# A change to a kernel

A Trainium2 kernel in raw Bass. Each change is traced through the code before it is run; then its result is given, and at the end why.

## The inputs

From the reference program:

~~~python
kernel_name = 'mk_xattn_ffn_d2_seqx_r4_d4caa7'
~~~

The reference program's inputs, by name, type and shape:

~~~text
x: float32 [32, 112, 256]
ctx_1024: float32 [32, 375, 256]
L0_xattn_Wk: float32 [256, 256]
L0_xattn_Wv: float32 [256, 256]
L0_xattn_bv: float32 [256]
L0_xattn_Wq: float32 [256, 256]
L0_xattn_bq: float32 [256]
L0_xattn_Wo: float32 [256, 256]
L0_xattn_bo: float32 [256]
L0_ffn_gate_kernel: float32 [256, 16]
L0_ffn_gate_bias: float32 [16]
L0_ffn_w_gate: float32 [16, 256, 128]
L0_ffn_w_up: float32 [16, 256, 128]
L0_ffn_w_down: float32 [16, 128, 256]
L0_ffn_sw_gate: float32 [256, 256]
L0_ffn_sw_up: float32 [256, 256]
L0_ffn_sw_down: float32 [256, 256]
L1_xattn_Wq: float32 [256, 256]
L1_xattn_bq: float32 [256]
L1_xattn_Wk: float32 [256, 256]
L1_xattn_bk: float32 [256]
L1_xattn_Wv: float32 [256, 256]
L1_xattn_bv: float32 [256]
L1_xattn_Wo: float32 [256, 256]
L1_xattn_bo: float32 [256]
L1_ffn_ew: float32 [6, 3]
L1_ffn_act_w: float32 [6]
L1_ffn_We: float32 [20, 256, 256]
L1_ffn_be: float32 [20, 256]
L1_ffn_Wq: float32 [6, 256, 256]
L1_ffn_Wk: float32 [6, 256, 256]
L1_ffn_Wv: float32 [6, 256, 256]
L1_ffn_Wo: float32 [6, 256, 256]
L1_ffn_ln_g: float32 [256]
L1_ffn_ln_b: float32 [256]
~~~

## The kernel

This version passes the check below. Parts that the changes do not touch are left out, as marked.

~~~python
from contextlib import ExitStack
import concourse.bass as bass
import numpy as np
from concourse import mybir
ALU = mybir.AluOpType
ACT = mybir.ActivationFunctionType
AX = mybir.AxisListType.X
F32 = mybir.dt.float32
F32R = mybir.dt.float32r
BF16 = mybir.dt.bfloat16
I32 = mybir.dt.int32
P = 128
B, S, D = 32, 112, 256
SC = 375
NT, CT = 3, 125
NB = 4
T = NB * S
G = B // NB
DC = D // P
E, M = 16, 128
NG, GE = 4, 4
XH, XD = 16, 16
NODES, PREV = 6, 5
FH, FD = 8, 32
STRIPS = 4
L0_EPS, DAG_EPS = 1e-5, 1e-6
MASKED = -1e30
DAG = []
_at = 0
for _c in range(NODES):
    _n = min(_c + 1, PREV)
    DAG.append(((_c - 1, _at + _n - 1), (_c - _n, _at), (_c - _n + _n // 2, _at + _n // 2)))
    _at += _n
HB = NB // 2
TH = HB * S
WINDOWS = 2 * (NODES + 1)
LAST = WINDOWS
def window_sets(w):
    batches = range(w % 2 * HB, w % 2 * HB + HB)
# ... lines 40 to 46 left out
def steps(w):
    return len(SETS[w]) + lag(w)
def pieces(w):
    if w == 0:
# ... lines 51 to 58 stand in the diff
    if w < WINDOWS - 1:
        return {0: [("keys", w)], 2: [("out", w)], 3: [("edge", w)], 4: [("values", w), ("queries", w)],
# ... lines 61 to 67 stand in the diff
SHARED_KEYS = (1, 2)
ORDER = [piece for w in range(WINDOWS) for i in range(steps(w)) for piece in pieces(w).get(i, [])]
BANK_ORDER = [piece for piece in ORDER if piece[0] != "values_end"]
NODE_OUTS = [r for name, r in ORDER if name == "out" and r > 2]
def rows(ap):
    return ap.rearrange("(c p) n -> p c n", p=P)
def build(nc, a, out):
    with ExitStack() as ctx:
        def sb(name, shape, dt=F32):
            return ctx.enter_context(nc.sbuf_tensor(name, shape, dt))
        def sem(name):
            return ctx.enter_context(nc.semaphore(name))
        bank = [ctx.enter_context(nc.psum_tensor(f"bank{i}", [P, 512], F32)) for i in range(8)]
        x2_dram = nc.dram_tensor("x2_scratch", [B * S, D], F32, kind="Internal").ap()
        x_wq, x_wk, x_wv, x_wo = (sb(f"x_w{n}", [P, DC, D]) for n in "qkvo")
        f_kk = sb("f_kk", [P, NODES, DC, D])
        f_vv = sb("f_vv", [P, NODES, DC, D])
        with ExitStack() as phase1_only:
            def sb_r(name, shape):
                return phase1_only.enter_context(nc.sbuf_tensor(name, shape, F32R))
            w_gu = sb_r("w_gu", [P, 2, 2, DC, 2, M])
            w_dn = sb_r("w_dn", [P, 2, 2, D])
            xr = sb_r("xr", [P, DC, 2, T])
            inr = sb_r("inr", [P, 2, 2, T])
            combr = sb_r("combr", [E, 2, T])
            ident_e = sb_r("ident_e", [E, E])
        f_edge = sb("f_edge", [P, NODES, DC, D])
        f_wq = sb("f_wq", [P, NODES, DC, D])
        f_wo = sb("f_wo", [P, NODES, DC, D])
        ident = sb("ident", [P, P])
        causal = sb("causal", [S, S])
# ... lines 99 to 105 left out
        half_mask = sb("half_mask", [P, 2])
# ... lines 107 to 110 left out
        ewc = sb("ewc", [P, NODES, 3])
        actw = sb("actw", [P, NODES])
        be_in = sb("be_in", [P, 3, NODES, DC])
        be_q = sb("be_q", [P, NODES, DC])
        be_kv = sb("be_kv", [P, 2, NODES, DC])
        ARENA = 33800
        arena = sb("arena", [P, ARENA])
        at = [0]
        def cut(*shape):
            n = int(np.prod(shape))
            v = arena[:, at[0]:at[0] + n]
            at[0] += n
            assert at[0] <= ARENA, at[0]
            names = "abcd"[:len(shape)]
            if len(shape) == 1:
                return v
            return v.rearrange(f"p ({' '.join(names)}) -> p {' '.join(names)}", **dict(zip(names, shape)))
        score0 = cut(DC, D)
        value0 = cut(DC, D)
        gatek = cut(DC, E)
        w_gate = cut(E + 2, DC, M)
# ... lines 132 to 143 stand in the diff
        pr0 = cut(NB, SC)
        oT = cut(DC, T)
        pT0 = cut(2, NT * S)
        at[0] = shared_at
# ... lines 148 to 155 left out
        th, inter = cut(2, T), cut(2, T)
        h1, h2 = cut(2, T), cut(2, T)
        at[0] = 0
        yg, x3 = cut(NB, D), cut(NB, D)
        cT = cut(DC, T)
        node = [cut(DC, T) for _ in range(NODES + 1)]
        keys = cut(DC, NB, STRIPS, S)
        qhT = cut(2, DC, T)
        aT = cut(DC, T)
        vx = cut(2, NB, D)
# ... lines 166 to 169 left out
        ynT = cut(DC, T)
# ... lines 171 to 173 left out
        causal_h = cut(STRIPS * S // 2).bitcast(BF16)
        stats = sb("stats", [S, NB, 6])
        mv = sb("mv", [S, NB, 2])
        rs_v, rs_y, rs_t = sb("rs_v", [S, NB]), sb("rs_y", [S, NB]), sb("rs_t", [S, NB])
# ... lines 178 to 184 stand in the diff
        inputs_used = sem("inputs_used")
        vec = sem("vec")
        norm_ready = sem("norm_ready")
        turned = sem("turned")
        xnT_ready = sem("xnT_ready")
        q_ps, q_ready = sem("q_ps"), sem("q_ready")
        s_ps, max_ready = sem("s_ps"), sem("max_ready")
        exp_done = sem("exp_done")
        t_ps, t_copied = sem("t_ps"), sem("t_copied")
        o_ps, o_ready = sem("o_ps"), sem("o_ready")
        out_ps = sem("out_ps")
        bias_added = sem("bias_added")
        logit_ps, sig_ready = sem("logit_ps"), sem("sig_ready")
        comb_ready, combT_ps, combT_ready = sem("comb_ready"), sem("combT_ps"), sem("combT_ready")
        gu_ps, th_ready = sem("gu_ps"), sem("th_ready")
        gu_hi, gu_lo = sem("gu_hi"), sem("gu_lo")
        dn_hi, dn_lo = sem("dn_hi"), sem("dn_lo")
        in_hi, in_lo = sem("in_hi"), sem("in_lo")
        x_hi, x_lo = sem("x_hi"), sem("x_lo")
        h1_done, h2_done = sem("h1_done"), sem("h2_done")
        cb_ps, inter_ready, down_ps = sem("cb_ps"), sem("inter_ready"), sem("down_ps")
        k_ps, k_ready = sem("k_ps"), sem("k_ready")
        v_ps, v_ready = sem("v_ps"), sem("v_ready")
        k_shared = sem("k_shared")
        e_ps, e_ready = sem("e_ps"), sem("e_ready")
# ... lines 210 to 220 stand in the diff
        block = ctx.enter_context(nc.Block())
        PROJECTION_BANKS = (4, 5, 7)
        def projection_bank(name, r):
            return bank[PROJECTION_BANKS[BANK_ORDER.index((name, r)) % 3]]
        def nth(name, r, alone):
            return 1 if alone else [q for what, q in ORDER if what == name].index(r) + 1
        def nth_node(r, alone):
            return 1 if alone else NODE_OUTS.index(r) + 1
# ... lines 229 to 267 stand in the diff
            to_all(bias0[:], a["L0_xattn_bo"])
            to_all(bo1[:], a["L1_xattn_bo"])
            to_all(ln_g[:], a["L1_ffn_ln_g"])
            to_all(ln_b[:], a["L1_ffn_ln_b"])
            to_all(ewc[:].rearrange("p n k -> p (n k)"), a["L1_ffn_ew"].rearrange("n k -> (n k)"))
# ... lines 273 to 284 stand in the diff
                for b in range(NB):
                    sp.dma_start(ctxg[0:CT, b], a["ctx"][bass.ds((g * NB + b) * SC, SC), :].rearrange(
                        "(t p) d -> p t d", p=CT)).then_inc(loaded, 16)
                sp.dma_start(ctxT[:], a["ctxT"][:, bass.ds(g * NB * SC, NB * SC)].rearrange(
                    "(c p) s -> p c s", p=P)).then_inc(loaded, 16)
            def wait_stored():
                sp.wait_ge(stored, 16)
# ... lines 292 to 304 stand in the diff
                    sp.sem_inc(x_loaded, 16)
                else:
                    load_x(g + 1)
                if not first:
                    wait_stored()
                sp.sem_inc(x1_free, 1)
                if not last:
                    sp.wait_ge(inputs_used, 1)
                    load_context(g + 1)
                sp.wait_ge(bias_added, 1)
                sp.wait_ge(result, 2)
                sp.dma_start(x2_dram[bass.ds(g * T, T), :].rearrange("(b s) d -> s b d", s=S), x1[0:S]).then_inc(stored, 16)
                if not last:
                    sp.wait_ge(loaded, LOADS)
                    release()
            group1(0, True, False)
            with sp.Fori(1, G - 1) as g:
# ... lines 322 to 324 left out
            def load_group2(g):
                sp.dma_start(yg[0:S], x2_dram[bass.ds(g * T, T), :].rearrange("(b s) d -> s b d", s=S)).then_inc(loaded, 16)
                for c in range(DC):
# ... lines 328 to 344 stand in the diff
            def store_group2(g):
                sp.wait_ge(result, 1)
                sp.dma_start(out[bass.ds(g * T, T), :].rearrange("(b s) d -> s b d", s=S), yf[0:S]).then_inc(stored, 16)
                wait_stored()
            def group2(g, first, last):
                sp.wait_ge(inputs_used, 1)
                if last:
                    sp.sem_inc(loaded, LOADS2)
                else:
                    load_group2(g + 1)
                if first:
                    sp.wait_ge(result, 1)
                else:
                    store_group2(g - 1)
                for s, name in ((k_ready, "keys"), (v_ready, "values"), (q_ready, "queries")):
                    sp.wait_ge(s, nth(name, -1, False))
                sp.wait_ge(o_ready, WINDOWS)
                release()
            group2(0, True, False)
            with sp.Fori(1, G - 1) as g:
                group2(g, False, False)
            group2(G - 1, False, True)
            store_group2(G - 1)
# ... lines 368 to 376 stand in the diff
                    for c in range(DC):
                        last = mm(bank[i % 8][:, o * D:(o + 1) * D], lhsT[:, c, o * P:(o + 1) * P], rhs[:, c, :],
                                  start=(c == 0), stop=(c == DC - 1))
# ... lines 380 to 382 left out
            for o in range(DC):
                for c in range(DC):
                    mm(bank[i % 8][:, o:o + 1], wk0[:, c, o * P:(o + 1) * P], raw_bq0[:, c:c + 1],
                       start=(c == 0), stop=(c == DC - 1))
            for k in range(2 * NODES):
                for o in range(DC):
                    for c in range(DC):
                        last = mm(bank[i % 8][:, 2 + 2 * k + o:3 + 2 * k + o], wkv[:, k, c, o * P:(o + 1) * P],
                                  be_in[:, 1 + k // NODES, k % NODES, c:c + 1], start=(c == 0), stop=(c == DC - 1))
# ... lines 392 to 394 left out
            for c in range(DC):
                last = mm(bank[i % 8][0:S, 0:D], raw_bv0[:, c:c + 1].to_broadcast([P, S]), wo0[:, c, :],
                          start=(c == 0), stop=(c == DC - 1))
            last.then_inc(fused, 1)
            def go():
                pe.wait_ge(go_pe, 1)
                pe.sem_clear(go_pe)
            def project(bank0, w, xT, done):
                for o in range(DC):
                    for c in range(DC):
                        last = mm(bank[bank0 + o][:, 0:T], w[:, c, o * P:(o + 1) * P], xT[:, c, :],
                                  start=(c == 0), stop=(c == DC - 1))
                    last.then_inc(done, 1)
            def project_tokens(bank0, xT, w, done):
                for b in range(NB):
                    for c in range(DC):
                        last = mm(bank[bank0 + b // 2][0:S, (b % 2) * D:(b % 2 + 1) * D],
                                  xT[:, c, b * S:(b + 1) * S], w[:, c, :], start=(c == 0), stop=(c == DC - 1))
                    if b % 2:
# ... lines 414 to 420 stand in the diff
                last.then_inc(turned, 1)
# ... lines 422 to 428 stand in the diff
                    for c in range(DC):
                        last = mm(bank[4 + b][0:S, 0:SC], qT[:, c, b * S:(b + 1) * S],
                                  ctxT[:, c, b * SC:(b + 1) * SC], start=(c == 0), stop=(c == DC - 1))
                    last.then_inc(s_ps, 1)
                for i in range(NB + 1):
                    if i < NB:
# ... lines 435 to 437 left out
                        for t in range(NT):
                            last = nc.tensor.transpose(bank[i % 2][0:CT, t * S:(t + 1) * S],
                                                       pr0[0:S, i, t * CT:(t + 1) * CT], ident[0:S, 0:S])
# ... lines 441 to 451 left out
                next_queries(4)
                pe.wait_ge(q_ready, DC)
                for b in range(NB):
                    pe.wait_ge(norm_ready, NB + b + 1)
                    for c in range(DC):
                        last = nc.tensor.transpose(bank[c][:, b * S:(b + 1) * S], xn[0:S, b, c * P:(c + 1) * P],
                                                   ident[0:S, 0:S])
                last.then_inc(turned, 1)
                pe.wait_ge(xnT_ready, 2 * DC)
                for b in range(NB):
                    for c in range(DC):
                        last = mm(bank[2][0:S, b * E:(b + 1) * E], xnT[:, c, b * S:(b + 1) * S], gatek[:, c, :],
# ... lines 464 to 476 left out
                for k in range(E + 4):
                    if k < E + 2:
# ... lines 479 to 481 left out
                        for w, bk in ((0, 4), (1, 6)):
                            for c in range(DC):
                                for i, (hl, xhl) in enumerate(((0, 0), (0, 1), (1, 0))):
                                    last = mm(bank[bk + k % 2][:, 0:T], w_gu[:, k % 2, w, c, hl, :], xr[:, c, xhl, :],
# ... lines 486 to 510 left out
            def project_half(bk, w, xT, h, done):
# ... lines 512 to 515 left out
                last.then_inc(done, 1)
# ... lines 517 to 521 left out
            def piece(name, r, alone=False):
# ... lines 523 to 525 left out
                if name == "keys":
                    bk = next_bank(name, r, k_ready, n)
                    w, src = (x_wk, cT) if r <= 0 else (f_kk[:, c], node[DAG[c][1][0] + 1])
                    project_half(bk, w, src, h, k_ps)
                elif name in ("values", "values_end"):
# ... lines 531 to 535 left out
                    w, src = (x_wv, cT) if r <= 0 else (f_vv[:, c], node[DAG[c][2][0] + 1])
# ... lines 537 to 539 left out
                elif name == "turn":
                    bk = next_bank(name, r, xnT_ready, n)
                    for b in range(HB):
                        if r:
                            pe.wait_ge(norm_ready, (0 if alone else NORMS[r]) + b + 1)
# ... lines 545 to 548 left out
                elif name == "queries":
                    bk = next_bank(name, r, q_ready, n)
                    if r <= 0:
                        pe.wait_ge(xnT_ready, nth("turn", r, alone))
                        project_half(bk, x_wq, ynT, h, q_ps)
                    else:
                        pe.wait_ge(e_ready, nth("edge", r, alone))
                        project_half(bk, f_wq[:, c], node[c + 1], h, q_ps)
                elif name == "edge":
                    bk = next_bank(name, r, e_ready, n)
                    if r <= 2:
                        pe.wait_ge(xnT_ready, nth("turn", r, alone))
                    else:
                        pe.wait_ge(node_ready, nth_node(r, alone))
                    project_half(bk, f_edge[:, c], node[c], h, e_ps)
                elif name == "out":
                    if r < LAST:
                        pe.wait_ge(o_ready, r)
                    if r <= 2:
                        bk = next_bank(name, r, x3_ready, r)
                        for b in range(HB):
                            last = project_batch(bk, aT, x_wo, h, b)
                        last.then_inc(out_ps, 1)
                    else:
                        bk = next_bank(name, r, node_ready, nth_node(r, alone))
                        project_half(bk, f_wo[:, c - 1], aT, h, out_ps)
                elif name == "final":
# ... lines 576 to 578 left out
                    for b in range(HB):
                        for i in range(DC):
                            last = nc.tensor.transpose(bk[0:S, b * D + i * P:b * D + (i + 1) * P],
                                                       node[NODES][:, i, h * TH + b * S:h * TH + (b + 1) * S], ident[:, :])
                    last.then_inc(fin_ps, 1)
            def scores(w, n, c, b, par):
                if n >= 3:
                    pe.wait_ge(exp_done, n - 2)
                last = mm(bank[n % 3][0:S, 0:T], qhT[:, par, c, b * S:(b + 1) * S],
                          keys[:, c, b].rearrange("p j s -> p (j s)"), start=True, stop=(w >= 2))
                if w < 2:
                    last = mm(bank[n % 3][0:S, 0:T], ident_h[0:S],
                              causal_h[0:S], start=False, stop=True)
                last.then_inc(s_ps, 1)
            def turn_probs(n):
# ... lines 594 to 596 left out
                for j in range(STRIPS):
                    last = nc.tensor.transpose(bank[3][0:S, j * S:(j + 1) * S],
                                               pn[0:S, n % SLOTS, j * S:(j + 1) * S], ident[0:S, 0:S])
                last.then_inc(t_ps, 1)
            def weigh(w, n, c, b, par):
                pe.wait_ge(t_copied, n + 1)
                for j in range(STRIPS):
                    col = c * P + 32 * j
                    last = mm(bank[6][32 * j:32 * j + 32, c * TH + b % HB * S:c * TH + (b % HB + 1) * S],
                              vx[0:S, par, b, col:col + 32] if w < 2 else vv[0:S, b, col:col + 32],
# ... lines 607 to 624 stand in the diff
                        if w - 1 in SHARED_KEYS:
                            pe.wait_ge(k_shared, SHARED_KEYS.index(w - 1) + 1)
                    for i in range(steps(w)):
                        t, o = i - lag(w), i - lag(w) - 1
# ... lines 629 to 641 left out
                        for name, r in pieces(w).get(i, []):
# ... lines 643 to 645 left out
            go()
            readouts.clear()
            piece("final", LAST - 1, alone=True)
            piece("out", LAST, alone=True)
            piece("final", LAST, alone=True)
        @block.scalar
        def _(act):
            def go():
                act.wait_ge(go_act, 1)
                act.sem_clear(go_act)
            def take_turned(k, dst, bank0):
                act.wait_ge(turned, k + 1)
                for c in range(DC):
                    nc.scalar.activation(dst[:, c, :], bank[bank0 + c][:, 0:T], ACT.Identity).then_inc(xnT_ready, 1)
            def split_gu(k):
                for i, w in enumerate((w_gate, w_up)):
# ... lines 662 to 670 left out
            def take_next_queries():
                take_turned(0, xnT, 4)
                for o in range(DC):
                    act.wait_ge(q_ps, o + 1)
                    nc.scalar.activation(qT[:, o, :], bank[6 + o][:, 0:T], ACT.Identity,
                                         bias=bq0[:, o:o + 1]).then_inc(q_ready, 1)
            go()
            take_next_queries()
            with act.Fori(0, G):
                go()
# ... lines 681 to 687 left out
                for c in range(DC):
                    nc.scalar.activation(oT[:, c, :], bank[2 + c][:, 0:T], ACT.Identity).then_inc(o_ready, 1)
                take_next_queries()
                take_turned(1, xnT, 0)
                for c in range(DC):
                    nc.scalar.activation(xr[:, c, 0, :], bank[c][:, 0:T], ACT.Identity).then_inc(x_hi, 1)
# ... lines 694 to 696 left out
                for k in range(E + 2):
# ... lines 698 to 700 left out
                    nc.scalar.activation(th[:, k % 2, :], bank[4 + k % 2][:, 0:T], ACT.Tanh,
# ... lines 702 to 708 left out
                    nc.scalar.activation(w_dn[:, k % 2, 0, :], w_down[:, k], ACT.Identity).then_inc(dn_hi, 1)
                split_inter(E + 1)
            def take_keys(r, strips, alone=False):
                h, c = 1 - r % 2, (r - 1) // 2
                bk = projection_bank("keys", r)
                act.wait_ge(k_ps, nth("keys", r, alone))
                for j, o in [(j, o) for j in strips for o in range(DC)]:
                    p = slice(32 * j, 32 * j + 32)
                    last = nc.scalar.activation(
                        keys[p, o, h * HB:(h + 1) * HB, j, :], bk[p, o * TH:(o + 1) * TH].rearrange("p (b s) -> p b s", b=HB),
# ... lines 719 to 722 left out
            def take_values(r):
                h, c = 1 - r % 2, (r - 1) // 2
                act.wait_ge(v_ps, nth("values", r, False))
                nc.scalar.activation(vv[0:S, h * HB:(h + 1) * HB, :],
                                     projection_bank("values", r)[0:S, :].rearrange("p (b d) -> p b d", b=HB),
                                     ACT.Identity, scale=ewc[0:S, c, 2:3]).then_inc(v_ready, 1)
            def take_final(r):
                h = 1 - r % 2
                act.wait_ge(fin_ps, r - LAST + 2)
                nc.scalar.activation(yf[0:S, h * HB:(h + 1) * HB, :],
                                     projection_bank("final", r)[0:S, :].rearrange("p (b d) -> p b d", b=HB),
                                     ACT.Identity).then_inc(fin_ready, 1)
            def take_queries(r, alone=False):
                h = 1 - r % 2
                bk = projection_bank("queries", r)
                act.wait_ge(q_ps, nth("queries", r, alone))
                for o in range(DC):
                    for par in range(2):
                        last = nc.scalar.activation(qhT[:, par, o, h * TH:(h + 1) * TH], bk[:, o * TH:(o + 1) * TH],
                                                    ACT.Identity, scale=half_mask[:, par:par + 1],
# ... lines 743 to 748 stand in the diff
                go()
                for w in range(WINDOWS):
                    for i in range(steps(w) + 1):
                        if i < len(SETS[w]):
# ... lines 753 to 763 left out
                        due = pieces(w).get(0, []) if i == 2 else []
                        due = due + (pieces(w).get(i - 1, []) if i >= 2 else [])
                        for name, r in due:
                            if name == "keys" and r:
                                take_keys(r, range(2) if r in SHARED_KEYS else range(STRIPS))
                            elif name == "values_end" and r > 0:
# ... lines 770 to 772 left out
                            elif name == "queries" and r <= 0:
                                take_queries(r)
            go()
# ... lines 776 to 778 left out
        def _(dve):
# ... lines 780 to 785 left out
            def go():
                dve.wait_ge(go_dve, 1)
                dve.sem_clear(go_dve)
                chain[0] = normalized[0] = 0
            normalized = [0]
            def norm_stats(src, batches=None):
                n = src.shape[1]
                if normalized[0] and batches is None:
                    dve.wait_ge(norm_ready, normalized[0])
                for b in batches or range(n):
                    last = V.bn_stats(stats[:, b, :], src[0:S, b, :])
# ... lines 797 to 803 left out
            def norm_guess(eps, n):
                v, y = rs_v[:, 0:n], rs_y[:, 0:n]
                link(V.tensor_scalar(v, mv[:, 0:n, 1], eps, None, ALU.add))
                link(V.tensor_single_scalar(y.bitcast(I32), v.bitcast(I32), 1, ALU.arith_shift_right))
                link(V.tensor_scalar(y.bitcast(I32), y.bitcast(I32), -1.0, float(0x5F3759DF), ALU.mult, ALU.add))
            def norm_newton(n):
                v, y, t = rs_v[:, 0:n], rs_y[:, 0:n], rs_t[:, 0:n]
                link(V.tensor_tensor(t, v, y, ALU.mult))
                link(V.scalar_tensor_tensor(t, t, -0.5, y, ALU.mult, ALU.mult))
                link(V.scalar_tensor_tensor(y, t, 1.5, y, ALU.add, ALU.mult))
            def norm_rsqrt(eps, n):
                norm_guess(eps, n)
                for _ in range(3):
                    norm_newton(n)
            def norm_apply(dst, src, batches=None):
                batches = batches or range(src.shape[1])
                for b in batches:
                    V.tensor_scalar(dst[0:S, b, :], src[0:S, b, :], mv[:, b, 0:1], rs_y[:, b:b + 1],
                                    ALU.subtract, ALU.mult).then_inc(norm_ready, 1)
                normalized[0] += len(batches)
            def norm_part(dst, src, eps, part):
                if part == 0:
                    dve.wait_ge(norm_ready, normalized[0])
                if part < 2:
                    norm_stats(src, range(part * HB, (part + 1) * HB))
                elif part == 2:
                    norm_means(NB)
                elif part == 3:
                    norm_guess(eps, NB)
                elif part < 7:
                    norm_newton(NB)
                else:
                    norm_apply(dst, src, range((part - 7) * HB, (part - 6) * HB))
            def layernorm(dst, src, eps):
# ... lines 838 to 844 stand in the diff
                V.tensor_scalar(bq1_half[:, par, :], bq1[:], half_mask[:, par:par + 1], None, ALU.mult)
            V.tensor_tensor(be_q[:], be_in[:, 0], ewc[:, :, 0:1].to_broadcast([P, NODES, DC]), ALU.mult)
            dsts = [score0[:], value0[:]] + [f_kk[:, i] for i in range(NODES)] + [f_vv[:, i] for i in range(NODES)]
            for i, dst in enumerate(dsts):
                dve.wait_ge(fused, i + 1)
                V.tensor_copy(dst, bank[i % 8][:, :].rearrange("p (c n) -> p c n", c=DC)).then_inc(fused_copied, 1)
# ... lines 851 to 853 left out
            for k in range(2):
                last = V.tensor_tensor(be_kv[:, k], bank[i % 8][:, 2 + k * NODES * DC:2 + (k + 1) * NODES * DC].rearrange(
                    "p (n c) -> p n c", c=DC), ewc[:, :, 1 + k:2 + k].to_broadcast([P, NODES, DC]), ALU.mult)
            last.then_inc(fused_copied, 1)
            dve.wait_ge(fused, i + 2)
            V.tensor_tensor(bias0[:], bank[(i + 1) % 8][0:S, 0:D], bias0[:], ALU.add).then_inc(result, 1)
# ... lines 860 to 893 left out
            def route_experts():
                ranks(E, less, rank, back)
                link(V.scalar_tensor_tensor(comb[0:S], rank[0:S], 3.5, s64, ALU.is_lt, ALU.mult))
                link(V.tensor_reduce(csum[0:S], comb[0:S], axis=AX, op=ALU.add))
                link(V.tensor_scalar(csum[0:S], csum[0:S], 1e-20, None, ALU.add))
# ... lines 899 to 906 stand in the diff
                    dve.wait_ge(s_ps, b + 1)
                    link(V.tensor_reduce(nmax[:, 0, b:b + 1], bank[4 + b][0:S, 0:SC], axis=AX, op=ALU.max))
                    V.tensor_scalar(nbias[:, 0, b:b + 1], nmax[:, 0, b:b + 1], -float(D) ** -0.5, None,
# ... lines 910 to 915 left out
                dve.wait_ge(x_loaded, 16)
                norm_stats(xg)
                dve.wait_ge(exp_done, NB)
                link(V.reciprocal(rinv[:, 0, :], rsum[:, 0, :]))
                norm_rsqrt(L0_EPS, NB)
                norm_apply(xnext, xg)
                dve.wait_ge(x1_free, 1)
                for b in range(NB):
                    dve.wait_ge(out_ps, b // 2 + 1)
                    last = V.scalar_tensor_tensor(x1[0:S, b, :], bank[b // 2][0:S, (b % 2) * D:(b % 2 + 1) * D],
                                                  rinv[:, 0, b:b + 1], xb[0:S, b, :], ALU.mult, ALU.add)
                last.then_inc(inputs_used, 1)
                dve.wait_ge(inputs_used, 1)
                layernorm(xn, x1, L0_EPS)
# ... lines 930 to 934 left out
                def hidden(k):
# ... lines 936 to 938 left out
                    V.scalar_tensor_tensor(h1[:, k % 2, :], th[:, k % 2, :], 1.0, bank[4 + k % 2][:, 0:T],
# ... lines 940 to 943 left out
                    V.scalar_tensor_tensor((inter if k < 2 else h2)[:, k % 2, :], h1[:, k % 2, :], 0.5,
                                           bank[6 + k % 2][:, 0:T], ALU.mult, ALU.mult).then_inc(h2_done, 1)
                def combine(k):
# ... lines 947 to 949 left out
                    V.tensor_tensor(inter[:, k % 2, :], h2[:, k % 2, :], bank[2 + k % 2][:, 0:T], ALU.mult).then_inc(inter_ready, 1)
# ... lines 951 to 956 left out
                link(V.tensor_copy(combr[:, 0, :], bank[3][0:E, 0:T]))
                V.tensor_tensor(combr[:, 1, :], bank[3][0:E, 0:T], combr[:, 0, :], ALU.subtract).then_inc(combT_ready, 1)
# ... lines 959 to 963 left out
                for h in range(2):
                    V.tensor_tensor(x1[0:S, 2 * h:2 * h + 2, :], bank[h][0:S, :].rearrange("p (b d) -> p b d", b=2),
                                    x1[0:S, 2 * h:2 * h + 2, :], ALU.add).then_inc(result, 1)
            def evacuate(name, r, alone=False):
# ... lines 968 to 973 left out
                if name == "values_end" and r <= 0:
                    dve.wait_ge(v_ps, nth(name, r, alone))
                    for par in range(2):
                        halves = "p (s w d) -> p s w d"
                        last = V.tensor_copy(
                            vx[0:S, par, batches, :].rearrange("p b n -> p (b n)").rearrange(halves, w=2, d=XD)[:, :, par, :],
                            bk[0:S, :].rearrange(halves, w=2, d=XD)[:, :, par, :])
                    last.then_inc(v_ready, 1)
                elif name == "keys" and r in SHARED_KEYS:
                    dve.wait_ge(k_ps, nth(name, r, alone))
                    for j, o in [(j, o) for j in (2, 3) for o in range(DC)]:
                        p = slice(32 * j, 32 * j + 32)
                        last = V.tensor_scalar(
                            keys[p, o, batches, j, :], bk[p, o * TH:(o + 1) * TH].rearrange("p (b s) -> p b s", b=HB),
                            ewc[p, c, 1:2], be_kv[p, 0, c, o:o + 1], ALU.mult, ALU.add)
                    last.then_inc(k_shared, 1)
                elif name == "turn":
                    dve.wait_ge(turned, nth(name, r, alone))
                    V.tensor_copy((ynT if r <= 0 else node[0])[:, :, cols], by_chunk).then_inc(xnT_ready, 1)
                elif name == "queries" and r >= 1:
                    dve.wait_ge(q_ps, nth(name, r, alone))
                    V.tensor_scalar(qhT[:, 0, :, cols], by_chunk, float(FD) ** -0.5, None, ALU.mult).then_inc(q_ready, 1)
                elif name == "edge":
# ... lines 997 to 1001 left out
                elif name == "out":
                    dve.wait_ge(out_ps, nth(name, r, alone))
# ... lines 1004 to 1019 left out
            def copy_probs(n):
# ... lines 1021 to 1023 left out
                V.tensor_copy(pT[0:S, n % SLOTS, :], bank[3][0:S, 0:T]).then_inc(t_copied, 1)
# ... lines 1025 to 1029 left out
            def norm_step(at):
                for r, when in NORM_X3.items():
                    batches = slice((r - 1) * HB, r * HB)
                    if at == when[0]:
# ... lines 1034 to 1041 stand in the diff
                    dve.wait_ge(fin_ready, 2)
                if slot == NORM_STEPS:
                    dve.wait_ge(loaded, 16 * (1 + DC))
                if 0 <= slot < NORM_STEPS:
                    norm_part(yf, yf, DAG_EPS, slot)
# ... lines 1047 to 1053 stand in the diff
                go()
                for w in range(WINDOWS):
                    for i in range(steps(w) + 1):
                        t = i - lag(w)
                        if i == 0 and w:
                            copy_probs(SETS[w - 1][-1][0])
                        due = pieces(w).get(0, []) if i == 2 else []
                        due = due + (pieces(w).get(i - 1, []) if i >= 2 else [])
# ... lines 1062 to 1067 left out
                        if i < len(SETS[w]):
                            n = SETS[w][i][0]
                            dve.wait_ge(s_ps, n + 1)
                            V.tensor_reduce(nbias[:, n % RING, :], bank[n % 3][0:S, 0:T].rearrange(
# ... lines 1072 to 1086 left out
            go()
            evacuate("out", LAST, alone=True)
            dve.wait_ge(fin_ready, 2)
            layernorm(yf, yf, DAG_EPS)
        @block.gpsimd
        def _(pool):
            def go():
                pool.wait_ge(go_pool, 1)
                pool.sem_clear(go_pool)
            def rows_add(dst, src, bias, done):
                nc.gpsimd.tensor_tensor(dst[0:S], src[0:S], bias[:].unsqueeze(1).to_broadcast([S, NB, D]),
                                        ALU.add).then_inc(done, 1)
            go()
            rows_add(xb, xg, bias0, bias_added)
            def low_gu(k):
                pool.wait_ge(gu_hi, k + 1)
                for i, w in enumerate((w_gate, w_up)):
# ... lines 1104 to 1110 left out
            with pool.Fori(0, G):
                go()
                low_gu(0)
                low_gu(1)
                pool.wait_ge(x_loaded, 16)
                pool.wait_ge(inputs_used, 1)
                rows_add(xb, xg, bias0, bias_added)
                for k in range(E + 2):
# ... lines 1119 to 1121 left out
                        low_inter(k - 1)
                    pool.wait_ge(dn_hi, k + 1)
                    nc.gpsimd.tensor_tensor(w_dn[:, k % 2, 1, :], w_down[:, k], w_dn[:, k % 2, 0, :],
                                            ALU.subtract).then_inc(dn_lo, 1)
# ... lines 1126 to 1138 stand in the diff
                                        ALU.mult).then_inc(scaled, 1)
                pool.wait_ge(scaled, 1)
                nc.gpsimd.tensor_tensor(yf[0:S], yf[0:S], res[0:S], ALU.add).then_inc(result, 1)
            with pool.Fori(0, G):
                go()
                rows_add(x3, yg, bo1, bias_added)
                for w in range(WINDOWS):
# ... lines 1146 to 1155 left out
                    if w == 8:
                        pool.wait_ge(x3_ready, 2)
                        pool.wait_ge(result, 1)
                        rows_add(res, x3, ln_b, bias_added)
            go()
            finish(NB)
def kernel(**inputs):
# ... lines 1163 to 1167 left out
    def col(b):
        return t(b.reshape(*b.shape[:-1], DC, P))
# ... lines 1170 to 1172 left out
    for name in ("L0_xattn_Wq", "L0_xattn_Wk", "L0_xattn_Wv", "L0_xattn_bo", "L0_ffn_gate_kernel", "L0_ffn_gate_bias",
                 "L0_ffn_w_gate", "L0_ffn_w_up", "L0_ffn_w_down", "L0_ffn_sw_gate", "L0_ffn_sw_up", "L0_ffn_sw_down",
                 "L1_xattn_bo", "L1_ffn_ew", "L1_ffn_act_w", "L1_ffn_We", "L1_ffn_Wq", "L1_ffn_Wk", "L1_ffn_Wv",
                 "L1_ffn_Wo", "L1_ffn_ln_g", "L1_ffn_ln_b"):
        arrays[name] = f[name]
    for name in ("L0_xattn_Wo", "L1_xattn_Wq", "L1_xattn_Wk", "L1_xattn_Wv", "L1_xattn_Wo", "L1_ffn_We"):
        arrays[name + "T"] = t(f[name])
    for name in ("L0_xattn_bq", "L0_xattn_bv", "L1_xattn_bq", "L1_xattn_bk", "L1_xattn_bv"):
        arrays[name] = col(f[name])
    arrays["L1_ffn_beT"] = col(f["L1_ffn_be"])
    i = np.arange(E)
    arrays["c_ident"] = np.eye(P, dtype=np.float32)
    arrays["c_causal"] = np.where(np.arange(S)[None, :] > np.arange(S)[:, None], MASKED, 0.0).astype(np.float32)
    arrays["c_half_mask"] = np.stack([(np.arange(P) // XD % 2 == par) for par in range(2)], 1).astype(np.float32)
# ... lines 1187 to 1190 left out
    aps = {k: nc.dram_tensor(f"in_{k}", v.shape, mybir.dt.from_np(v.dtype), kind="ExternalInput").ap()
# ... lines 1192 to 1196 left out
~~~

## The check

Each version is built for the chip and then run in the instruction-level simulator with its race detector on. The run must end, and the outputs must be finite and agree with the reference within bounds. A version can fail by a data race, a semaphore race, a deadlock, NaN or inf, wrong values, a read of memory that it has not written, or a refusal by the build. The simulator fills memory that was never written with NaN and refuses most reads of bytes that still belong to an earlier tile.

## Change 1, to the kernel above

~~~diff
--- before.py
+++ after.py
@@ -51,8 +51,8 @@
         return {1: [("out", LAST)], 3: [("keys", 0)], 5: [("turn", 0)], 7: [("queries", 0)],
                 8: [("values", 0), ("values_end", 0)], 9: [("final", LAST - 1)], 10: [("final", LAST)]}
     if w == 1:
-        return {2: [("out", 1)], 5: [("turn", 1)], 6: [("edge", 1), ("keys", 1)], 7: [("queries", 1)],
-                8: [("values", 1), ("values_end", 1)]}
+        return {2: [("out", 1)], 7: [("turn", 1)], 8: [("edge", 1), ("keys", 1)], 9: [("queries", 1)],
+                10: [("values", 1), ("values_end", 1)]}
     if w == 2:
         return {1: [("out", 2)], 4: [("turn", 2)],
                 5: [(name, 2) for name in ("edge", "keys", "queries", "values", "values_end")]}
@@ -61,7 +61,7 @@
                 5: [("values_end", w)]}
     return {0: [("keys", -1)], 2: [("out", w)], 3: [("turn", -1)], 4: [("queries", -1)],
             5: [("values", -1), ("values_end", -1)]}
-NORM_X3 = {1: ((1, 3), (1, 4), (1, 5)), 2: ((2, 2), (2, 3), (2, 4))}
+NORM_X3 = {1: ((1, 3), (1, 4), (1, 5), (1, 6), (1, 7)), 2: ((2, 2), (2, 3), (2, 3), (2, 3), (2, 4))}
 NORM_FROM, NORM_STEPS = 3, 9
 FINAL_DONE = NORM_FROM + (NORM_STEPS - 1) // 2
 NORMS = {1: 0, 2: HB, "final": 2 * HB, -1: 2 * HB + NB}
@@ -132,12 +132,15 @@
         w_up = cut(E + 2, DC, M)
         w_down = cut(E + 2, D)
         tiles_at = at[0]
+        ARENA_PHASE0 = 28 * DC * D
+        at[0] = ARENA - ARENA_PHASE0
         wk0, wq0, wv0, wo0 = cut(DC, D), cut(DC, D), cut(DC, D), cut(DC, D)
         weT = cut(2 * NODES, DC, D)
         wkv = cut(2 * NODES, DC, D)
         at[0] = tiles_at
-        xg, xn, x1, xb = cut(NB, D), cut(NB, D), cut(NB, D), cut(NB, D)
-        xnext = cut(NB, D)
+        xg, xnext = cut(NB, D), cut(NB, D)
+        assert at[0] <= ARENA - ARENA_PHASE0
+        xn, x1, xb = cut(NB, D), cut(NB, D), cut(NB, D)
         xnT, qT = cut(DC, T), cut(DC, T)
         ctxg, ctxT = cut(NB, NT, D), cut(DC, NB * SC)
         shared_at = at[0]
@@ -178,7 +181,8 @@
         RING = 8
         nmax, nbias = sb("nmax", [S, RING, NB]), sb("nbias", [S, RING, NB])
         rsum, rinv = sb("rsum", [S, RING, NB]), sb("rinv", [S, RING, NB])
-        setup_loaded = sem("setup_loaded")
+        attn_loaded = sem("attn_loaded")
+        fuse_loaded = sem("fuse_loaded")
         fused = sem("fused")
         fused_copied = sem("fused_copied")
         loaded = sem("loaded")
@@ -210,11 +214,13 @@
         rinv_ready, normed = sem("rinv_ready"), sem("normed")
         x3_ready, node_ready = sem("x3_ready"), sem("node_ready")
         fin_ps, fin_ready = sem("fin_ps"), sem("fin_ready")
+        zeroed = sem("zeroed")
         scaled = sem("scaled")
         result = sem("result")
         x_loaded = sem("x_loaded")
         x1_free = sem("x1_free")
         wo_loaded, edge_q_loaded = sem("wo_loaded"), sem("edge_q_loaded")
+        rest_loaded = sem("rest_loaded")
         stored = sem("stored")
         go_pe, go_act, go_dve, go_pool = sem("go_pe"), sem("go_act"), sem("go_dve"), sem("go_pool")
         counts = {}
@@ -229,39 +235,22 @@
         @block.sync
         def _(sp):
             def release(*engines):
-                sp.sem_clear(range(setup_loaded.num, x1_free.num + 1))
+                sp.sem_clear(range(attn_loaded.num, x1_free.num + 1))
                 for s in engines or (go_pe, go_act, go_dve, go_pool):
                     sp.sem_inc(s, 1)
-            n = [0]
-            def load(dst, src):
-                n[0] += 16
-                sp.dma_start(dst, src).then_inc(setup_loaded, 16)
-            load(wq0[:], rows(a["L0_xattn_Wq"]))
-            load(wk0[:], rows(a["L0_xattn_Wk"]))
-            load(wv0[:], rows(a["L0_xattn_Wv"]))
-            load(wo0[:], rows(a["L0_xattn_WoT"]))
-            for i in range(NODES):
-                load(weT[:, i], rows(a["L1_ffn_WeT"][DAG[i][1][1]]))
-                load(weT[:, NODES + i], rows(a["L1_ffn_WeT"][DAG[i][2][1]]))
-                load(wkv[:, i], rows(a["L1_ffn_Wk"][i]))
-                load(wkv[:, NODES + i], rows(a["L1_ffn_Wv"][i]))
-            load(x_wq[:], rows(a["L1_xattn_WqT"]))
-            load(x_wk[:], rows(a["L1_xattn_WkT"]))
-            load(x_wv[:], rows(a["L1_xattn_WvT"]))
-            load(x_wo[:], rows(a["L1_xattn_WoT"]))
-            load(gatek[:], rows(a["L0_ffn_gate_kernel"]))
-            for c in range(DC):
-                load(w_gate[:, 2:, c], a["L0_ffn_w_gate"][:, c * P:(c + 1) * P, :].rearrange("e p m -> p e m"))
-                load(w_up[:, 2:, c], a["L0_ffn_w_up"][:, c * P:(c + 1) * P, :].rearrange("e p m -> p e m"))
-                load(w_gate[:, 0:2, c], a["L0_ffn_sw_gate"][c * P:(c + 1) * P, :].rearrange("p (e m) -> p e m", m=M))
-                load(w_up[:, 0:2, c], a["L0_ffn_sw_up"][c * P:(c + 1) * P, :].rearrange("p (e m) -> p e m", m=M))
-            load(w_down[:, 2:], a["L0_ffn_w_down"].rearrange("e p n -> p e n"))
-            load(w_down[:, 0:2], rows(a["L0_ffn_sw_down"]))
-            load(ident[:], a["c_ident"])
-            load(causal[:], a["c_causal"])
-            load(half_mask[:], a["c_half_mask"])
+            def load(dst, src, done):
+                counts[done.name] = counts.get(done.name, 0) + 16
+                sp.dma_start(dst, src).then_inc(done, 16)
             def to_all(dst, src):
-                load(dst, src.partition_broadcast(dst.shape[0]))
+                load(dst, src.partition_broadcast(dst.shape[0]), attn_loaded)
+            load(wk0[:], rows(a["L0_xattn_Wk"]), attn_loaded)
+            load(wq0[:], rows(a["L0_xattn_Wq"]), attn_loaded)
+            load(wv0[:], rows(a["L0_xattn_Wv"]), attn_loaded)
+            load(wo0[:], rows(a["L0_xattn_WoT"]), attn_loaded)
+            sp.dma_start(xg[0:S], a["x"][0:T, :].rearrange("(b s) d -> s b d", s=S)).then_inc(x_loaded, 16)
+            load(ident[:], a["c_ident"], attn_loaded)
+            load(causal[:], a["c_causal"], attn_loaded)
+            load(half_mask[:], a["c_half_mask"], attn_loaded)
             to_all(earlier[:], a["c_earlier"])
             to_all(later_n[:], a["c_later_n"])
             to_all(gbias[:], a["L0_ffn_gate_bias"])
@@ -273,12 +262,28 @@
             to_all(actw[:], a["L1_ffn_act_w"])
             for dst, name in ((raw_bq0, "L0_xattn_bq"), (raw_bv0, "L0_xattn_bv"), (bq1, "L1_xattn_bq"),
                               (bk1, "L1_xattn_bk"), (bv1, "L1_xattn_bv")):
-                load(dst[:], a[name])
+                load(dst[:], a[name], attn_loaded)
             for i in range(NODES):
                 for k in range(3):
-                    load(be_in[:, k, i], a["L1_ffn_beT"][DAG[i][k][1]])
-            sp.wait_ge(setup_loaded, n[0])
-            counts["setup"] = n[0]
+                    load(be_in[:, k, i], a["L1_ffn_beT"][DAG[i][k][1]], attn_loaded)
+            for i in range(NODES):
+                load(weT[:, i], rows(a["L1_ffn_WeT"][DAG[i][1][1]]), fuse_loaded)
+                load(weT[:, NODES + i], rows(a["L1_ffn_WeT"][DAG[i][2][1]]), fuse_loaded)
+                load(wkv[:, i], rows(a["L1_ffn_Wk"][i]), fuse_loaded)
+                load(wkv[:, NODES + i], rows(a["L1_ffn_Wv"][i]), fuse_loaded)
+            load(gatek[:], rows(a["L0_ffn_gate_kernel"]), rest_loaded)
+            for c in range(DC):
+                chunk = slice(c * P, (c + 1) * P)
+                load(w_gate[:, 2:, c], a["L0_ffn_w_gate"][:, chunk, :].rearrange("e p m -> p e m"), rest_loaded)
+                load(w_up[:, 2:, c], a["L0_ffn_w_up"][:, chunk, :].rearrange("e p m -> p e m"), rest_loaded)
+                load(w_gate[:, 0:2, c], a["L0_ffn_sw_gate"][chunk, :].rearrange("p (e m) -> p e m", m=M), rest_loaded)
+                load(w_up[:, 0:2, c], a["L0_ffn_sw_up"][chunk, :].rearrange("p (e m) -> p e m", m=M), rest_loaded)
+            load(w_down[:, 2:], a["L0_ffn_w_down"].rearrange("e p n -> p e n"), rest_loaded)
+            load(w_down[:, 0:2], rows(a["L0_ffn_sw_down"]), rest_loaded)
+            load(x_wq[:], rows(a["L1_xattn_WqT"]), rest_loaded)
+            load(x_wk[:], rows(a["L1_xattn_WkT"]), rest_loaded)
+            load(x_wv[:], rows(a["L1_xattn_WvT"]), rest_loaded)
+            load(x_wo[:], rows(a["L1_xattn_WoT"]), rest_loaded)
             def load_x(g):
                 sp.dma_start(xg[0:S], a["x"][bass.ds(g * T, T), :].rearrange("(b s) d -> s b d", s=S)).then_inc(x_loaded, 16)
             def load_context(g):
@@ -292,13 +297,12 @@
                 sp.sem_clear(stored)
             LOADS = 16 * (1 + NB)
             sp.wait_ge(result, 1)
-            load_x(0)
+            release(go_pe, go_act, go_pool)
             load_context(0)
-            sp.wait_ge(x_loaded, 16)
             sp.wait_ge(loaded, LOADS)
-            release()
             sp.wait_ge(q_ready, DC)
             sp.wait_ge(bias_added, 1)
+            sp.wait_ge(rest_loaded, counts[rest_loaded.name])
             release()
             def group1(g, first, last):
                 if last:
@@ -328,17 +332,15 @@
                     sp.dma_start(cT[:, c].rearrange("p (b s) -> p b s", b=NB),
                                  a["ctxT"][c * P:(c + 1) * P, bass.ds(g * NB * SC, NB * SC)].rearrange(
                                      "p (b s) -> p b s", b=NB)[:, :, 0:S]).then_inc(loaded, 16)
+            release()
+            LOADS2 = 16 * (1 + DC)
+            load_group2(0)
             for i in range(NODES):
                 sp.dma_start(f_wo[:, i], rows(a["L1_ffn_Wo"][i])).then_inc(wo_loaded, 16)
             for i in range(NODES):
                 sp.dma_start(f_edge[:, i], rows(a["L1_ffn_We"][DAG[i][0][1]])).then_inc(edge_q_loaded, 16)
                 sp.dma_start(f_wq[:, i], rows(a["L1_ffn_Wq"][i])).then_inc(edge_q_loaded, 16)
-            release(go_pool)
-            sp.wait_ge(result, 1)
-            LOADS2 = 16 * (1 + DC)
-            load_group2(0)
-            sp.wait_ge(loaded, LOADS2)
-            release(go_pe, go_act, go_dve)
+            sp.wait_ge(zeroed, 2)
             for s in (k_ready, v_ready, q_ready):
                 sp.wait_ge(s, 1)
             release()
@@ -368,9 +370,11 @@
         @block.tensor
         def _(pe):
             mm = nc.tensor.matmul
-            pe.wait_ge(setup_loaded, counts["setup"])
+            pe.wait_ge(attn_loaded, counts[attn_loaded.name])
             jobs = [(wq0, wk0), (wv0, wo0)] + [(weT[:, i], wkv[:, i]) for i in range(2 * NODES)]
             for i, (lhsT, rhs) in enumerate(jobs):
+                if i == 2:
+                    pe.wait_ge(fuse_loaded, counts[fuse_loaded.name])
                 if i >= 8:
                     pe.wait_ge(fused_copied, i - 7)
                 for o in range(DC):
@@ -414,7 +418,8 @@
                         last.then_inc(done, 1)
             def next_queries(bank0, alone=False):
                 for b in range(NB):
-                    pe.wait_ge(norm_ready, b + 1)
+                    if not alone:
+                        pe.wait_ge(norm_ready, b + 1)
                     for c in range(DC):
                         last = nc.tensor.transpose(bank[bank0 + c][:, b * S:(b + 1) * S], xnext[0:S, b, c * P:(c + 1) * P],
                                                    ident[0:S, 0:S])
@@ -422,7 +427,7 @@
                 pe.wait_ge(xnT_ready, DC)
                 project(bank0 + 2, score0, xnT, q_ps)
             go()
-            next_queries(4)
+            next_queries(4, alone=True)
             with pe.Fori(0, G):
                 go()
                 for b in range(NB):
@@ -607,18 +612,20 @@
                               pT[0:S, n % SLOTS, j * S:(j + 1) * S], start=(par == 0), stop=(par == 1 or w >= 2))
                 last.then_inc(o_ps, 1)
             go()
+            pe.wait_ge(loaded, 16 * (1 + DC))
             for name in ("keys", "values", "values_end", "turn", "queries"):
                 if name == "values":
                     pe.wait_ge(k_ready, 1)
                 readouts.clear()
                 piece(name, -1, alone=True)
             pe.wait_ge(wo_loaded, 16 * NODES)
-            pe.wait_ge(edge_q_loaded, 32 * NODES)
             with pe.Fori(0, G):
                 readouts.clear()
                 go()
                 for w in range(WINDOWS):
                     sets = SETS[w]
+                    if w == 1:
+                        pe.wait_ge(edge_q_loaded, 32 * NODES)
                     if w:
                         pe.wait_ge(k_ready, w)
                         pe.wait_ge(q_ready, w)
@@ -743,6 +750,7 @@
                                                     bias=bq1_half[:, par, o:o + 1])
                 last.then_inc(q_ready, 1)
             go()
+            act.wait_ge(zeroed, 1)
             take_keys(-1, range(STRIPS), alone=True)
             take_queries(-1, alone=True)
             with act.Fori(0, G):
@@ -838,7 +846,9 @@
                 norm_stats(src)
                 norm_rsqrt(eps, src.shape[1])
                 norm_apply(dst, src)
-            dve.wait_ge(setup_loaded, counts["setup"])
+            dve.wait_ge(x_loaded, 16)
+            layernorm(xnext, xg, L0_EPS)
+            dve.wait_ge(attn_loaded, counts[attn_loaded.name])
             V.tensor_copy(ident_e[:], ident[0:E, 0:E])
             link(V.tensor_scalar(half_mask[:], half_mask[:], float(XD) ** -0.5, None, ALU.mult))
             for par in range(2):
@@ -899,8 +909,6 @@
                 link(V.reciprocal(csum[0:S], csum[0:S]))
                 V.scalar_tensor_tensor(comb[0:S], comb[0:S], 2.5, csum[0:S].unsqueeze(2).to_broadcast([S, NB, E]),
                                        ALU.mult, ALU.mult).then_inc(comb_ready, 1)
-            go()
-            layernorm(xnext, xg, L0_EPS)
             with dve.Fori(0, G):
                 go()
                 for b in range(NB):
@@ -1034,8 +1042,12 @@
                         dve.wait_ge(x3_ready, r)
                         norm_stats(x3[:, batches])
                     if at == when[1]:
-                        norm_rsqrt(L0_EPS, HB)
-                    if at == when[2]:
+                        norm_guess(L0_EPS, HB)
+                        norm_newton(HB)
+                    for part in when[2:4]:
+                        if at == part:
+                            norm_newton(HB)
+                    if at == when[4]:
                         norm_apply(yn[:, batches], x3[:, batches])
             def norm_slot(slot):
                 if slot == 0:
@@ -1047,7 +1059,9 @@
                 elif NORM_STEPS <= slot < 2 * NORM_STEPS:
                     norm_part(yn, yg, L0_EPS, slot - NORM_STEPS)
             go()
+            dve.wait_ge(loaded, 16 * (1 + DC))
             layernorm(yn, yg, L0_EPS)
+            dve.wait_ge(zeroed, 1)
             for name in ("values_end", "turn"):
                 evacuate(name, -1, alone=True)
             with dve.Fori(0, G):
@@ -1126,13 +1140,13 @@
                 low_inter(E + 1)
             go()
             nc.gpsimd.memset(keys[:], 0.0)
-            nc.gpsimd.memset(vx[0:S], 0.0)
+            nc.gpsimd.memset(vx[0:S], 0.0).then_inc(zeroed, 1)
             nc.gpsimd.tensor_copy(ident_h[0:S], ident[0:S, 0:S])
             nc.gpsimd.tensor_copy(causal_h[0:S].rearrange("p (j s) -> p j s", j=STRIPS),
                                   causal[:].unsqueeze(1).to_broadcast([S, STRIPS, S]))
             for tile in (aT, node[NODES], res):
                 last = nc.gpsimd.memset(tile[:], 0.0)
-            last.then_inc(result, 1)
+            last.then_inc(zeroed, 1)
             def finish(normalized):
                 pool.wait_ge(norm_ready, normalized)
                 nc.gpsimd.tensor_tensor(yf[0:S], yf[0:S], ln_g[:].unsqueeze(1).to_broadcast([S, NB, D]),
~~~

### Trace

1. Hunks in order.
 - `pieces(1)`: turn, edge/keys, queries and values move from steps 5, 6, 7, 8 to 7, 8, 9, 10.
 - `NORM_X3`: five entries each instead of three.
 - Arena: setup weights move to the end; `xg`, `xnext` come first; `xn`, `x1`, `xb` follow.
 - Semaphores: `attn_loaded`, `fuse_loaded`, `zeroed` and `rest_loaded` are new; `setup_loaded` goes.
 - SP: loads split over three semaphores; `xg` loaded early; first release without `go_dve`; phase 2 starts with one full `release()` and early loads.
 - PE: waits split; `next_queries(alone=True)` drops `norm_ready`; waits on `loaded` and `edge_q_loaded`.
 - ACT, DVE: waits on `zeroed`; the first layernorm moves into setup.
 - `norm_step` split; Pool increments `zeroed` twice.

2. Arena. `tiles_at` = 512 + 512 + 32 + 3·4608 = 14880 elements. `xg` is 14880–15904 and `xnext` 15904–16928. `ARENA - ARENA_PHASE0` = 33800 − 28·512 = 19464, so the assert holds. Setup weights take 4·512 + 2·12·512 = 14336 and end at exactly 33800, which `at[0] <= ARENA` admits. `xn`, `x1`, `xb` run 16928–20000, the same 5·1024 total as before, so later cuts start where they did.

3. Overlap: `xb` (18976–20000) lies over `wk0` and the start of `wq0`; `xnT`, `qT`, `ctxg`, `ctxT` lie over the rest of `wq0`, `wv0`, `wo0`, `weT` and the start of `wkv`. Can one be written while PE reads a weight? Pool and ACT write after `go_pool`/`go_act`, and `load_context(0)` runs after the release; all follow `sp.wait_ge(result, 1)`. That increment comes from the `bias0` instruction, which waits for the last `fused` from PE. The Trainium skill's tensor-engine page says matmuls complete in program order, so every weight read is over. The early `xg` DMA and the DVE write of `xnext` touch only 14880–16928, below 19464, and `rest_loaded` targets end at 14880.

4. Setup loads. Jobs 0 and 1 need `wq0, wk0, wv0, wo0`: all `attn_loaded`. Job 2 onwards needs `weT, wkv`: `if i == 2: pe.wait_ge(fuse_loaded, ...)`. Bias matmuls read `raw_bq0`, `be_in`, `raw_bv0`, all counted in `attn_loaded`. DVE's `half_mask`, `ewc`, `bq1` follow its own `attn_loaded` wait. `counts` is filled by the sync block before PE and DVE bodies read it, as `counts["setup"]` was. Each wait asks for its full total, so no partial set of DMAs satisfies it.

5. `rest_loaded`: `gatek`, `w_gate`, `w_up`, `w_down`, `x_w*`. Their readers sit behind the second release, and SP waits `counts[rest_loaded.name]` before it. The preludes read only `score0`, `xnext`, `ident`, `bq0`, `xg`, `bias0`. The semaphore is declared after `x1_free`, outside the cleared range, so an in-flight DMA cannot meet a clear.

6. The first clear. `release(go_pe, go_act, go_pool)` clears `attn_loaded` through `x1_free`. DVE waited `x_loaded` 16 and `attn_loaded`, PE waited `attn_loaded` and `fuse_loaded`; all precede `result`. `norm_ready` got 4 increments and `vec` some, from DVE instructions ahead of the `bias0` one; the skill describes the VectorE queue as strict FIFO. DVE has nothing between `result` and its loop `go()`, which resets `chain` and `normalized`. Does it get one token per `go()`? The removed DVE `go()` matches the omitted `go_dve`, and the second release supplies the loop's first.

7. Removed `norm_ready` wait. PE transposes `xnext` after `go_pe`, hence after `result`, which follows `norm_apply` on DVE. Banks 4–7 were last read by DVE copies before the same increment. Inside the loop `alone` is false and the wait remains. Pool's first `rows_add(xb, xg, ...)` reads an `xg` whose landing DVE already awaited. `load_x(1)` overwrites `xg` only after `bias_added` 1.

8. Phase 2 start. `release()` gives four tokens, then `load_group2(0)` raises `loaded` to 16·(1+2) = 48. `yg` is 0–1024 and `cT` 2048–2944, over finished phase-1 weights. Pool clears `keys` (9216–12800), `vx` (15488–17536), `aT`, `node[6]` and `res`; the printed ones are disjoint from the DMA targets. The cuts for `res` and `yn` are left out, as is the end of group 1 in lines 322–324.

9. Are `loaded` and the zeros awaited by each reader? PE: `pe.wait_ge(loaded, 48)` before `keys`. DVE: the same before `layernorm(yn, yg)`. ACT writes `keys` after `zeroed` 1, carried by the `vx` memset. Could that fire before the `keys` memset is done? The skill's GPSIMD page has each core start its next instruction after its share of the previous one, and completion needs all eight, idle ones included. So `zeroed` 1 covers both memsets. DVE writes `vx` after its own `zeroed` wait.

10. The following clear. SP waits `zeroed` 2, then `k_ready`, `v_ready`, `q_ready` at 1. ACT's wait on `zeroed` precedes `k_ready`; DVE's precedes `v_ready`; PE's wait on `loaded` precedes `k_ps` and thus `k_ready`. DVE's turn precedes `xnT_ready`, the queries and `q_ready`. Nothing is still waiting when the range clears. `ident_h`, `causal_h`, `aT`, `node[NODES]` and `res` have loop readers, behind `zeroed` 2. The old `result` increment and its wait disappear together.

11. `edge_q_loaded` is now waited at `w == 1`. Window 0 holds out 14 (`f_wo`, after `wo_loaded`), keys, turn, queries and values 0 (`x_w*`), and finals. The first `f_edge` use is edge 1 at window 1 step 8, and `f_wq` at step 9. The semaphore is never cleared, so later trips pass.

12. Window 1 schedule. Does step 10 exist? `steps(w)` is left out, but window 0 already uses step 10, and both windows below 2 are treated alike (`w < 2`) with HB batches each. DVE and ACT iterate to `steps(w)` inclusive, so step 10 is evacuated at 11. Order within the window is unchanged, so `BANK_ORDER` and banks are unchanged.

13. Cycle between PE and DVE? The turn at step 7 waits on `norm_apply` at (1, 7); before it was step 5 against (1, 5). Edge at 8 is evacuated at 9, where queries waits on it, again the old spacing. Step 7 still carries a score set as step 5 did, if there are eight. Window 2 waits `k_ready` 2, `q_ready` 2, `k_shared` 1, all produced by step 9 or 10 evacuations inside window 1. Half 0 of `keys` and `qhT` is overwritten later than before, while window 1 reads half 1.

14. Newton count. Half 1: (1,4) guess and one, (1,5) one, (1,6) one: three. Half 2: (2,3) guess and one, then `when[2:4]` both equal (2,3): three. `rs_*` and `mv` are shared, but x3 norms end at (2,4) and the sliced norms begin at `NORM_FROM` = 3, so state is not mixed.

15. Weighing. No printed fault remains. The riskiest new access is ACT and DVE writing `keys` and `vx` while Pool still works; `act.wait_ge(zeroed, 1)` and `dve.wait_ge(zeroed, 1)` close it. Residual risk lies in the unseen `lag(1)` and unseen cuts. The forecast is a pass.

Verdict before the run: it passes the check (chance of passing: 83 in 100).

### Result

The version passed the check.

## Why change 1 passed

A near version failed with a semaphore race:

~~~text
SemaphoreRace: SP (I-148) increments semaphore 165:go_dve from 0 to 1 but is not ordered after DVE (I-3421), which cleared it: on hardware the increment may land before that and be discarded.
~~~

From that version to this one:

~~~diff
--- before.py
+++ after.py
@@ -298,5 +298,5 @@
             LOADS = 16 * (1 + NB)
             sp.wait_ge(result, 1)
-            release()
+            release(go_pe, go_act, go_pool)
             load_context(0)
             sp.wait_ge(loaded, LOADS)
@@ -910,5 +910,4 @@
                 V.scalar_tensor_tensor(comb[0:S], comb[0:S], 2.5, csum[0:S].unsqueeze(2).to_broadcast([S, NB, E]),
                                        ALU.mult, ALU.mult).then_inc(comb_ready, 1)
-            go()
             with dve.Fori(0, G):
                 go()
~~~

The easiest break is the handshake over `go_dve`. Its rule comes from the message: an increment must be ordered after the clear before it, or it "may land before that and be discarded".

In the near version SP's first `release()` also incremented `go_dve`, and a lone `go()` on DVE cleared it just ahead of `with dve.Fori(0, G):`. SP's next `release()` follows waits on `loaded`, `q_ready`, `bias_added` and `rest_loaded`. DVE feeds none of these after that clear: the layernorm had moved ahead of `result`, and `next_queries(4, alone=True)` skips `norm_ready`. So the second increment was unordered. The message names `go_dve`, SP I-148 and DVE I-3421; that these are the second release and that lone `go()` is likely.

`release(go_pe, go_act, go_pool)` together with the removed `go()` keeps this version right. The first `go_dve` increment is now the second release's, with no earlier DVE clear of it to race; the loop's `go()` takes it.

The kernel before the change had both a full release and the DVE `go()`. There `layernorm(xnext, xg, L0_EPS)` came after the `go()`, and PE's wait on `norm_ready` carried the order through `turned`, `xnT_ready` and `q_ps` to ACT's `q_ready`, which SP awaited.

The trace in hindsight. The forecast was right. Step 6 decided it: it paired the removed `go()` with the omitted `go_dve`. It counted tokens, though, and did not ask whether each increment is ordered after the previous clear, the hazard the near run showed. Step 15 put the main risk at `zeroed` instead.

Step 5 is false in "The preludes read only `score0`, `xnext`, `ident`, `bq0`, `xg`, `bias0`": `project(bank0 + 2, score0, xnT, q_ps)` also reads `xnT`, and ACT reads PSUM banks. Its conclusion about `rest_loaded` stands.

Step 7 is loose in "last read by DVE copies": the `be_kv` and `bias0` `tensor_tensor` instructions are the last to read two of those banks. The order still holds, because the `bias0` one carries the `result` increment and the others precede it on DVE.

Step 12 is false in "`steps(w)` is left out": `return len(SETS[w]) + lag(w)` is printed, and only `lag` and `SETS` are left out.

Steps 8, 12 and 13 leaned on left-out lines: the cuts of `res` and `yn`, the end of group 1, `lag`, `SETS`. The pass settles these for the simulator; no chip run is shown.

To carry over. When an engine's work moves ahead of a start signal, check that the signaller still waits on something that engine does after clearing the signal; if nothing is left, drop both that signal and its wait or give the signaller such a wait, and count order as well as tokens.
